# A change to a kernel

A Trainium2 kernel in raw Bass. Each change is traced through the code before it is run; then its result is given, and at the end why.

## The inputs

The reference program's inputs, by name, type and shape:

~~~text
x: float32 [1, 2048, 256]
ctx_2048: float32 [1, 1601, 512]
mask_S_fk1: float32 [2048]
mask_S_fk0: float32 [2048]
L0_xattn_Wq: float32 [256, 1024]
L0_xattn_Wk: float32 [512, 1024]
L0_xattn_Wv: float32 [512, 1024]
L0_xattn_Wo: float32 [1024, 256]
L0_xattn_bo: float32 [256]
L0_xattn_token_indices_A: int32 [2]
L0_xattn_token_indices_B: int32 [2]
L1_xattn_wq: float32 [256, 256]
L1_xattn_wk: float32 [512, 64]
L1_xattn_wv: float32 [512, 64]
L1_xattn_wo: float32 [256, 256]
L1_xattn_norm_w: float32 [256]
L2_xattn_Wq: float32 [256, 1024]
L2_xattn_Wk: float32 [512, 1024]
L2_xattn_Wv: float32 [512, 1024]
L2_xattn_Wo: float32 [1024, 256]
L2_xattn_bo: float32 [256]
L2_xattn_token_indices_A: int32 [2]
L2_xattn_token_indices_B: int32 [2]
L3_xattn_Wq: float32 [256, 1024]
L3_xattn_Wk: float32 [512, 1024]
L3_xattn_Wv: float32 [512, 1024]
L3_xattn_Wo: float32 [1024, 256]
L3_xattn_bo: float32 [256]
L3_xattn_token_indices_A: int32 [2]
L3_xattn_token_indices_B: int32 [2]
~~~

## The kernel

This version passes the check below. Parts that the changes do not touch are left out, as marked.

~~~python
from contextlib import ExitStack
import numpy as np
import concourse.bass as bass
from concourse import mybir
from concourse.alu_op_type import AluOpType as ALU
F32 = mybir.dt.float32
F32R = mybir.dt.float32r
I32 = mybir.dt.int32
ACT = mybir.ActivationFunctionType
AX = mybir.AxisListType
P128 = 128
BIG, HEADS, D = 3, 16, 64
GROUPS, D1 = 4, 16
ROUNDS = HEADS // GROUPS
NQ, NK, C, CC = 2048, 1601, 256, 512
PAIRS = HEADS // 2
QT, KT = NQ // P128, -(-NK // P128)
KREST = NK - (KT - 1) * P128
KP = NK + 1
KCH = [(0, 402), (402, 400), (802, 400), (1202, 400)]
JQ = NQ // 512
CT, CCT = C // P128, CC // P128
SUNITS = QT * len(KCH)
SUPPRESS, SCALE, EPS = 20.0, 0.125, 1e-5
NROWS = 5
NONE = 4096
SCALE1 = D1 ** -0.5
# ... lines 28 to 33 stand in the diff
SROWS = D + 4
MXROW = SROWS
# ... lines 36 to 38 left out
QUADS = BIG * PAIRS // 4
NW = BIG * PAIRS + 1
# ... lines 41 to 43 left out
def words(ap):
    return ap.bitcast(F32)
def part(n, j, parts=4):
    return range(n * j // parts, n * (j + 1) // parts)
PV = [range(t, min(t + 2, KT)) for t in range(0, KT, 2)]
STEPS = len(PV)
ROW_STEP = STEPS - 2
BEFORE_ROW = sum(len(PV[g + 1]) for g in range(ROW_STEP)) * JQ
def units(h, g):
    ahead = 0 if g + 1 < STEPS else 1
    return [(ahead, t, j) for t in PV[(g + 1) % STEPS] for j in range(JQ)] if h + ahead < HEADS else []
def s_tiles(h, g, u):
    if g >= ROW_STEP:
        v = u + (JQ * len(PV[ROW_STEP + 1]) if g > ROW_STEP else 0)
        return 2, (part(SUNITS, v, HU) if h + 2 < HEADS else range(0))
    v = JQ * sum(len(PV[i + 1]) for i in range(g)) + u
    if h + 1 >= HEADS:
        return 1, range(0)
    return 1, (part(SUNITS, v, BEFORE_ROW) if h == 0 else part(SUNITS, HU - BEFORE_ROW + v, HU))
# ... lines 63 to 78 left out
def pool_tiles(h):
    return list(range(3, KT if h + 1 < HEADS else 5))
def z_banks(H):
    return H + H // HEADS
def adds_before(tiles, H):
    return sum(2 * len(tiles(i % HEADS)) for i in range(H))
# ... lines 85 to 91 stand in the diff
        first = l * HEADS
        for q in range(QITEMS):
            out += [("s", first, i) for i in q_tiles(q)]
            if q == ROW_ITEM:
                out.append(("m", first, 0))
        for h in range(HEADS):
            for g in range(STEPS):
                for u in range(len(units(h, g))):
# ... lines 100 to 103 left out
                    ahead, tiles = s_tiles(h, g, u)
# ... lines 105 to 110 left out
RING = ring_order()
RING_AT = {k: i for i, k in enumerate(RING)}
DVE_AT = {}
for _k in RING:
    if _k[0] != "z":
        DVE_AT[_k] = len(DVE_AT) + 1
def before_order():
    out = [("c", t, 0) for t in range(KT)]
    out += [("k", 0, c) for c in range(4)]
    for qd in range(QUADS):
# ... lines 121 to 123 left out
        if qd == X_QUAD:
            out += [("x", i, 0) for i in range(QT // 2)]
# ... lines 126 to 132 stand in the diff
                if takes_row(h, g, u):
                    out.append(("m", h + 1, 0))
                if group_o_item(h, g, u) is not None:
# ... lines 136 to 142 stand in the diff
    return out + [("z", HEADS - 1, 0)] + [("o", ROUNDS - 1, i) for i in range(8)]
GRING = group_order()
# ... lines 145 to 151 stand in the diff
def attention_layers(nc, a):
    with ExitStack() as ctx:
        base = 16512
        def at(name, shape, offset, dt=F32):
            return nc.alloc_sbuf_tensor_at(name, shape, dt, offset=offset)
        def sem(name):
            return ctx.enter_context(nc.semaphore(name))
# ... lines 159 to 161 left out
        ident = at("ident", [128, 128], o)
        ones = at("ones", [128, 128], o + 512)
# ... lines 164 to 167 left out
        tok_i = at("tok_i", [NROWS, BIG, 4], o + 2624, I32)
        tok = at("tok", [NROWS, BIG, 4], o + 2688)
# ... lines 170 to 175 stand in the diff
        xacc = at("xacc", [128, CT, NQ], o)
        o += 16384
# ... lines 178 to 180 left out
        QS = [at(f"QS{b}", [128, NQ], o + 8192 * b, F32R) for b in range(3)]
        o += 3 * 8192
        QX = [at(f"QX{b}", [128, NQ], o + 8192 * b, F32R) for b in range(2)]
        o += 2 * 8192
        KS = [at(f"KS{b}", [128, KP], o + 6432 * b, F32R) for b in range(3)]
# ... lines 186 to 191 stand in the diff
        o += 2 * 6656
        P = at("P", [128, NP, JQ, 512], o)
        staging = [o + 32768 + 4096 * i for i in range(NSTG - 5)]
        xh = at("xh", [128, CT, NQ], o, F32R)
# ... lines 196 to 207 stand in the diff
        stw = [at(f"stw{i}", [128, 512], b) for i, b in enumerate(staging)]
        On = at("On", [128, NQ], o)
        Onl = at("Onl", [128, NQ], o, F32R)
        o += 8192
        Oraw = at("Oraw", [128, 2, 512], o)
        Zs = at("Zs", [128, 512], o + 4096)
        R4 = at("R4", [128, 512], o + 6144)
# ... lines 215 to 256 left out
        KG = [KS[1], KX[0], KS[0], KX[1]]
        GQ = [QX[0], QX[1], QS[2]]
        Q4hi, Q4lo = QS[0], QS[1]
        dK = dram("k_parts", (BIG * PAIRS, 2, 2, D, KP))
        dKG = dram("gk_parts", (2, 128, KP))
        dV = dram("v_tiles", (BIG * PAIRS, 128, KT, 128))
        dWq = dram("wq_parts", (BIG, 2, 128, PAIRS, CT, 128))
        dQ = dram("q_parts", (BIG * PAIRS, 2, 128, NQ))
        dExt = dram("key_rows", (BIG, NROWS, KP))
        dBias = dram("bias_rows", (2, 2, NQ))
        def bank(name):
            return ctx.enter_context(nc.psum_tensor(name, [128, 512], F32))
        ST = [bank(f"ST{i}") for i in range(3)]
        SS = [bank(f"SS{i}") for i in range(3)]
        OA, OB = bank("OA"), bank("OB")
# ... lines 272 to 278 stand in the diff
        d_wv = [sem(f"d_wv{b}") for b in range(2)]
# ... lines 280 to 283 left out
        pool_set, pool_sv, pool_vg = sem("pool_set"), sem("pool_sv"), sem("pool_vg")
# ... lines 285 to 303 left out
        dve_ss, act_z = sem("dve_ss"), sem("act_z")
        dve_m = sem("dve_m")
        pe_st, act_p, pe_pv = sem("pe_st"), sem("act_p"), sem("pe_pv")
        dve_a, pool_a = sem("dve_a"), sem("pool_a")
# ... lines 308 to 315 stand in the diff
        gpe_s, gdve_ss = sem("gpe_s"), sem("gdve_ss")
# ... lines 317 to 321 left out
        gpool_on = sem("gpool_on")
        def wait(eng, s, value):
            if value > 0:
                eng.wait_ge(s, value)
        def wait_bank(eng, at):
            if at < len(PB):
                return
            kind, n, c = BEFORE[at - len(PB)]
# ... lines 330 to 339 left out
        def wait_ring(eng, at):
            if at < len(SS):
                return
            kind, n, i = RING[at - len(SS)]
            if kind == "z":
                eng.wait_ge(act_z, z_banks(n) + i + 1)
            else:
                eng.wait_ge(dve_ss, DVE_AT[kind, n, i])
        def wait_group_ring(eng, at):
            if at < len(GS):
                return
# ... lines 351 to 361 stand in the diff
            wait(eng, dve_a, added_by(dve_tiles, H, t))
            wait(eng, pool_a, added_by(pool_tiles, H, t))
        def added_by(tiles, H, t):
            mine = tiles(H % HEADS)
            return adds_before(tiles, H) + 2 * (mine.index(t) + 1) if t in mine else 0
        def k_stored(m):
            return 32 + 64 * (m // 2) if m % 2 == 0 else 64 * (m // 2 + 1)
        def group_columns(w, first):
# ... lines 370 to 382 left out
        def _(sp):
# ... lines 384 to 569 left out
            def head(l, h):
# ... lines 571 to 573 left out
                if pair_going_out(l, h) is not None:
# ... lines 575 to 577 left out
                    max_row(H + 1)
# ... lines 579 to 584 stand in the diff
                    load_head_b(H + 3)
# ... lines 586 to 592 left out
                    load_head_qx(H + 2)
# ... lines 594 to 605 stand in the diff
                    src = (hi, lo)[r]
# ... lines 607 to 616 stand in the diff
                             words(mrow[:, :])).then_inc(gd_m, 16)
            def group_denominators(h):
                rows = Oraw[D1::QD, h % 2, :].rearrange("j (a b) -> j a b", b=D1)
                sp.wait_ge(gact_o, h + 1)
                wait(sp, gdve_r, h - 1)
                sp.dma_start(R[:, h % 2, 0:D1], rows).then_inc(gd_z, 16)
# ... lines 623 to 636 stand in the diff
                    if h > 0:
# ... lines 638 to 640 left out
                    if h + 1 < HEADS:
# ... lines 642 to 647 stand in the diff
                        sp.dma_start(gwo[:, :], a["gwo"][h // GROUPS, :, :]).then_inc(gd_wo, 16)
                    if h == HEADS - 3:
                        sp.wait_ge(gpe_q, JQ * HEADS // QHEADS)
                        for r in range(2):
                            load_wq(1, r)
                        for n in range(PAIRS, PAIRS + 2):
                            load_v(n)
                        load_wo(PAIRS)
                    sp.wait_ge(gpe_st, (h + 1) * HU)
                    if h == HEADS - 4:
                        load_head_k(HEADS)
                    if h == HEADS - 3:
# ... lines 660 to 667 stand in the diff
                load_head_kx(HEADS + 1)
# ... lines 669 to 682 left out
        def _(gp):
            gp.memset(ident[:, :], 0.0).then_inc(pool_set, 1)
            gp.wait_ge(pool_set, 1)
            gp.affine_select(out=ident[:, :], in_=ident[:, :], compare_op=ALU.not_equal, fill=1.0, base=0,
# ... lines 687 to 693 stand in the diff
            gp.wait_ge(act_g, 4)
            gp.memset(Vg[:, :, :].rearrange("p t (g d) -> p (t g) d", g=GROUPS)[:, :, D1:QD], 1.0).then_inc(pool_vg, 1)
            def divide(H, j):
                c, r, e = j // 2, slice(64 * (j % 2), 64 * (j % 2) + 64), H % 2
                if H % HEADS == HEADS - 1:
                    gp.wait_ge(dve_r, z_banks(H) + c + 1)
                else:
                    gp.wait_ge(d_r, r_spread(H))
                gp.wait_ge(act_o, 2 * H + c + 1)
                wait(gp, pe_o, 8 * (H // 2))
                wait(gp, pool_on, 4 * H + j)
                gp.tensor_tensor(On[64 * e:64 * e + 64, j * 512:(j + 1) * 512], Oraw[r, c, :], R[r, c, :], ALU.mult)\
                    .then_inc(pool_on, 1)
            def output_lo(n, j):
                q = slice(j * 512, (j + 1) * 512)
                gp.wait_ge(act_onh, 4 * split_before(n) + j + 1)
                gp.tensor_tensor(Onl[:, q], On[:, q], words(Onh[:, j % 2, :]), ALU.subtract).then_inc(pool_onl, 1)
            def head(H):
                first, l, h = adds_before(pool_tiles, H), H // HEADS, H % HEADS
                if pair_going_out(l, h) is not None:
                    for j in range(2, JQ):
                        output_lo(pair_going_out(l, h), j)
                for t in range(3, KT):
                    if t == KT - 1 and pair_ended(l, h) is not None:
# ... lines 718 to 723 stand in the diff
                        gp.wait_ge(pool_on, 4 * H - 3 + t - 7)
                    if t not in pool_tiles(H % HEADS):
                        continue
                    for c in range(2):
                        q = slice(2 * c, 2 * c + 2)
                        out = acc[H % 2][0:k, q, :]
                        gp.wait_ge(act_p, HU * H + JQ * t + 2 * c + 2)
                        if t == 3:
                            gp.wait_ge(dve_a, added_by(dve_tiles, H, 2) - 1 + c)
                        else:
                            gp.wait_ge(pool_a, first + 2 * (t - 4) + c + 1)
                        gp.tensor_tensor(out, out, P[0:k, slot(H, t), q, :], ALU.add).then_inc(pool_a, 1)
            def group_divide(h):
                g = h % GROUPS
                gp.wait_ge(gact_z, h + 1)
                if g == 0 and h > 0:
                    gp.wait_ge(gpe_o, 8 * (h // GROUPS))
                for j in range(JQ):
# ... lines 742 to 756 stand in the diff
                    i = n % QITEMS % NSTG
                    gp.wait_ge(act_qw, n + 1)
                    gp.tensor_tensor(stq[i][:, 0, :], stw[i][:, :], stq[i][:, 1, :], ALU.subtract)\
# ... lines 760 to 767 left out
        def _(pe):
            def transpose_x():
                pe.wait_ge(d_xin, 32)
                for i in range(QT // 2):
                    at = BEFORE_AT["x", i, 0]
                    wait_bank(pe, at)
                    for k in range(4):
                        t, ct = 2 * i + k // 2, k % 2
# ... lines 776 to 782 stand in the diff
                at, k = BEFORE_AT["c", t, 0], rows_of(t)
                wait_bank(pe, at)
                for ct in range(CCT):
                    last = pe.transpose(PB[at % 8][:, ct * 128:ct * 128 + k],
                                        c_land[0:k, t, ct * 128:(ct + 1) * 128], ident[0:k, 0:k])
                last.then_inc(pe_set, 1)
            pe.wait_ge(dve_cl, KT + 1)
            def project_k(m):
                pe.wait_ge(dve_wk, m + 1)
                for c, (o, w) in enumerate(KCH):
# ... lines 793 to 795 left out
                    for ct in range(CCT):
                        pe.matmul(bank, wkh[b][:, ct, :], ch[:, ct, k], start=ct == 0, stop=False)
                        pe.matmul(bank, wkh[b][:, ct, :], cl[:, ct, k], start=False, stop=False)
                        last = pe.matmul(bank, wkl[b][:, ct, :], ch[:, ct, k], start=False, stop=ct == CCT - 1)
# ... lines 800 to 933 left out
            def head(l, h):
                H = l * HEADS + h
                for g in range(STEPS):
                    for u, (on, t, j) in enumerate(units(h, g)):
# ... lines 938 to 942 left out
                        ahead, tiles = s_tiles(h, g, u)
                        for i in tiles:
                            s_tile(H + ahead, i)
                    pe.wait_ge(act_p, HU * H + JQ * (PV[g][-1] + 1))
                    for t in PV[g]:
# ... lines 948 to 952 left out
            def end(l):
                for i in range(8):
# ... lines 955 to 972 stand in the diff
                          KG[h % GROUPS][0:MROW, o:o + w], start=True, stop=True).then_inc(gpe_s, 1)
            def group_transpose_max(h):
                at = GRING_AT["m", h, 0]
                pe.wait_ge(gdve_m, h + 1)
                wait_group_ring(pe, at)
                pe.transpose(GS[at % 4][0:QT, 0:128], negm[:, :], ident[:, :]).then_inc(gpe_m, 1)
            def group_scores(h, t, j):
                n, k = HU * h + JQ * t + j, rows_of(t)
# ... lines 981 to 985 left out
            def group_values(h, t):
# ... lines 987 to 989 left out
                for j in range(JQ):
                    last = pe.matmul(OA[j * QD:j * QD + QD, :], Vg[0:k, t, g * QD:g * QD + QD],
# ... lines 992 to 998 left out
            def group_output(rnd, i):
# ... lines 1000 to 1002 left out
                if ct == 0:
                    pe.wait_ge(gpool_on, 4 * GROUPS * rnd + 4 * (GROUPS - 1) + j + 1)
# ... lines 1005 to 1007 left out
            def group_head(h):
                for g in range(STEPS):
                    for u, (on, t, j) in enumerate(units(h, g)):
# ... lines 1011 to 1013 left out
                        if group_o_item(h, g, u) is not None:
# ... lines 1015 to 1021 stand in the diff
                    for t in PV[g]:
                        group_values(h, t)
                    if takes_sums(h, g):
                        group_sums(h - 1)
# ... lines 1026 to 1044 stand in the diff
                pe.wait_ge(pool_vg, 1)
                pe.wait_ge(dve_sel, 4)
# ... lines 1047 to 1059 left out
            for t in range(QT):
                if t >= 3:
                    pe.wait_ge(dve_out, t - 2)
                for ct in range(CT):
                    last = pe.transpose(ST[t % 3][:, ct * 128:(ct + 1) * 128], xacc[:, ct, t * 128:(t + 1) * 128],
# ... lines 1065 to 1067 left out
        def _(act):
            def copy(out, in_):
                return act.activation(out, in_, ACT.Copy)
# ... lines 1071 to 1214 left out
            def head(l, h):
                H = l * HEADS + h
                for g in range(STEPS):
# ... lines 1218 to 1225 left out
                    if g == 4 and pair_ended(l, h) is not None:
                        weights_hi(pair_ended(l, h))
                    if g == STEPS - 2 and pair_ended(l, h) is not None:
                        for j in range(2):
                            output_hi(pair_ended(l, h), j)
                if h == 0:
                    wait_stored(l, range(5))
# ... lines 1233 to 1243 stand in the diff
                copy(Z2[:, h % 2, :], GS[GRING_AT["z", h, 0] % 4][:, :]).then_inc(gact_z, 1)
            def group_take_o(h):
                act.wait_ge(gpe_pv, KT * (h + 1))
                wait(act, gpe_z, h - 1)
                wait(act, gpool_on, 4 * (h - 1))
                copy(Oraw[:, h % 2, :], OA[:, :]).then_inc(gact_o, 1)
            def group_exps(h, t, j):
                n, k, at = HU * h + JQ * t + j, rows_of(t), KT * h + t
# ... lines 1252 to 1254 left out
                act.activation(PG[slot(h, t) * JQ + j][0:k, :], ST[n % 3][0:k, :], ACT.Exp, scale=SCALE1).then_inc(gact_p, 1)
            def group_head(h):
                for g in range(STEPS):
                    if takes_sums(h, g - 1):
# ... lines 1259 to 1281 stand in the diff
                for h in range(HEADS):
                    group_head(h)
# ... lines 1284 to 1291 left out
        def _(dve):
# ... lines 1293 to 1299 left out
            def split_group():
                dve.wait_ge(act_wk, 1)
                for r in range(2):
                    last = dve.tensor_tensor(group_columns(wkl[0], r * D1), group_columns(wk_raw[r], 0),
# ... lines 1304 to 1313 left out
            def split_wq(n):
                dve.wait_ge(act_wq, n + 1)
                dve.tensor_tensor(wqs_l[n % 2][:, :, :], wq_raw[n % 2][:, :, :], wqs_h[n % 2][:, :, :], ALU.subtract)\
                    .then_inc(dve_wq, 1)
            def take_k(m, chunks=range(4)):
                for c in chunks:
# ... lines 1320 to 1322 left out
                    dve.tensor_tensor(skl[m % 2][:, o:o + w], bank[:, 0:w], skh[m % 2][:, o:o + w], ALU.subtract)\
# ... lines 1324 to 1330 stand in the diff
                    dve.tensor_copy(tok[:, :, :], tok_i[:, :, :]).then_inc(dve_tok, 1)
                    dve.wait_ge(dve_tok, 1)
                    dve.tensor_scalar(tok_add[:, :, :], tok[:, :, :], 0.0, float(NK), ALU.is_lt, ALU.mult).then_inc(dve_tok, 1)
                    dve.wait_ge(dve_tok, 2)
                    dve.tensor_tensor(tok[:, :, :], tok[:, :, :], tok_add[:, :, :], ALU.add).then_inc(dve_tok, 1)
# ... lines 1336 to 1445 left out
            def head(l, h):
                H = l * HEADS + h
                for g in range(STEPS):
                    for u in range(len(units(h, g))):
# ... lines 1450 to 1453 left out
                        ahead, tiles = s_tiles(h, g, u)
# ... lines 1455 to 1458 left out
                    if h + 1 < HEADS:
                        for t in dve_tiles(h)[g:g + 1]:
                            add(H, t)
                    else:
                        for t in PV[g]:
                            if t in dve_tiles(h):
                                add(H, t)
                    if h > 0 and g == 2:
# ... lines 1467 to 1484 stand in the diff
                dve.tensor_reduce(mpart[h % 2][:, i // len(KCH), c:c + 1], GS[GRING_AT["s", h, i] % 4][:, 0:w],
                                  AX.X, ALU.max).then_inc(gdve_ss, 1)
            def group_head_max(h):
                dve.wait_ge(gdve_ss, GDVE_AT["s", h, SUNITS - 1])
                wait(dve, gpe_m, h)
                dve.tensor_reduce(negm[:, :], mpart[h % 2][:, :, :], AX.X, ALU.max, negate=True).then_inc(gdve_m, 1)
            def group_max_row(h):
                dve.wait_ge(gpe_m, h + 1)
                wait(dve, gd_m, 16 * h)
                dve.tensor_copy(mrow[:, :], GS[GRING_AT["m", h, 0] % 4][0:QT, 0:128]).then_inc(gdve_ss, 1)
            def group_reciprocals(h):
                dve.wait_ge(gd_z, 16 * (h + 1))
                wait(dve, gd_r, 16 * (h - 1))
                dve.reciprocal(R[:, h % 2, D1:2 * D1], R[:, h % 2, 0:D1]).then_inc(gdve_r, 1)
            def group_add(rnd, i):
                ct, j = i % CT, i // CT
                dve.wait_ge(gpe_o, 8 * rnd + i + 1)
                x = xacc[:, ct, j * 512:(j + 1) * 512]
                dve.tensor_tensor(x, GS[GRING_AT["o", rnd, i] % 4][:, :], x, ALU.add).then_inc(gdve_ss, 1)
            def group_head(h):
                for g in range(STEPS):
                    for u in range(len(units(h, g))):
                        if takes_row(h, g, u):
                            group_max_row(h + 1)
# ... lines 1509 to 1549 stand in the diff
                for i in range(8):
# ... lines 1551 to 1589 left out
    gwq = np.stack([quadrants(gq[:, :, r]) for r in range(ROUNDS)] + [quadrants(gq[:, :, 0])])
    gwo = np.zeros((ROUNDS, GROUPS, QD, C), f)
# ... lines 1592 to 1618 left out
~~~

## The check

Each version is built for the chip and then run in the instruction-level simulator with its race detector on. The run must end, and the outputs must be finite and agree with the reference within bounds. A version can fail by a data race, a semaphore race, a deadlock, NaN or inf, wrong values, a read of memory that it has not written, or a refusal by the build. The simulator fills memory that was never written with NaN and refuses most reads of bytes that still belong to an earlier tile.

## Change 1, to the kernel above

~~~diff
--- before.py
+++ after.py
@@ -28,6 +28,9 @@
 QD = 32
 QHEADS = 8
 MROW = 3 * QD + D1
+EARLY = 8
+Q_ORDER = (1, 2, 3, 0)
+Q_UNITS = SUNITS // JQ
 NP = 7
 HU = KT * JQ
 QITEMS = PAIRS * JQ
@@ -85,7 +88,14 @@
 def group_o_item(h, g, u):
     return 4 * g + u // 2 if h % GROUPS == 1 and h > GROUPS and g < 2 and u % 2 == 0 else None
 def group_q_item(h, g, u):
-    return 2 * g + u // 4 if h % QHEADS == QHEADS - 2 and h + 2 < HEADS and g < 2 and u % 4 == 1 else None
+    return 2 * g + u // 4 if h == GROUPS and g < 2 and u % 4 == 1 else None
+def group_split_item(h, g, u):
+    return 2 * g + u // 4 if h == QHEADS - 2 and g < 2 and u % 4 == 1 else None
+def group_tiles(h, g, u):
+    if h > 0 or g >= ROW_STEP:
+        return s_tiles(h, g, u)
+    v = JQ * sum(len(PV[i + 1]) for i in range(g)) + u
+    return 1, [EARLY + i for i in part(SUNITS - EARLY, v, BEFORE_ROW)]
 def ring_order():
     out = []
     for l in range(BIG):
@@ -126,7 +136,8 @@
         out += [("k", 1 + 4 * qd + i, c) for i in range(4) for c in range(4)]
     return out
 def group_order():
-    out = [("q", 0, j) for j in range(JQ)] + [("s", 0, i) for i in range(SUNITS)] + [("m", 0, 0)]
+    out = [("i", 0, j) for j in range(3)] + [("w", 0, 0), ("i", 0, 3)]
+    out += [("s", 0, i) for i in range(SUNITS)] + [("m", 0, 0)] + [("s", 1, i) for i in range(EARLY)]
     for h in range(HEADS):
         for g in range(STEPS):
             for u in range(len(units(h, g))):
@@ -136,7 +147,7 @@
                     out.append(("o", h // GROUPS - 1, group_o_item(h, g, u)))
                 if group_q_item(h, g, u) is not None:
                     out.append(("q", h // QHEADS + 1, group_q_item(h, g, u)))
-                ahead, tiles = s_tiles(h, g, u)
+                ahead, tiles = group_tiles(h, g, u)
                 out += [("s", h + ahead, i) for i in tiles]
             if takes_sums(h, g):
                 out.append(("z", h - 1, 0))
@@ -145,7 +156,7 @@
 GRING_AT = {k: i for i, k in enumerate(GRING)}
 GDVE_AT = {}
 for _k in GRING:
-    if _k[0] != "z":
+    if _k[0] not in "ziw":
         GDVE_AT[_k] = len(GDVE_AT) + 1
 BEFORE = before_order()
 BEFORE_AT = {k: i for i, k in enumerate(BEFORE)}
@@ -170,6 +181,7 @@
         tok_add = at("tok_add", [NROWS, BIG, 4], o + 2752)
         row_no = at("row_no", [NROWS, 8], o + 2816, I32)
         first_row = at("first_row", [NROWS, 1], o + 2848)
+        eps = at("eps", [128, 1], o + 2944)
         nw = at("nw", [128, CT], o + 2880)
         bo = at("bo", [128, BIG, CT], o + 2912)
         o += 3072
@@ -186,6 +198,8 @@
         o += 3 * 6432
         gwq = at("gwq", [128, CT, 128], o - 6432)
         gwo = at("gwo", [128, C], o - 6432 + 1024)
+        gw0 = at("gw0", [128, CT, 128], o - 6432 + 2048)
+        pick = at("pick", [128, JQ, 128], o - 6432 + 3072)
         KX = [at(f"KX{b}", [128, KP], o + 6432 * b, F32R) for b in range(2)]
         o += 2 * 6432
         Vp = [at(f"Vp{b}", [128, KT, 128], o + 6656 * b) for b in range(2)]
@@ -196,12 +210,13 @@
         xl = at("xl", [128, CT, NQ], o + 16384, F32R)
         PG = [at(f"PG{i}", [128, 512], o + 2048 * i) for i in range(NP * JQ)]
         x_out = at("x_out", [128, QT, C], o)
-        rawQ = at("rawQ", [128, NQ], o + 32768)
+        Q0 = at("Q0", [128, 512], o + 16384)
         o += 8192 * NP
         acc = [at(f"acc{b}", [128, JQ, 512], o + 8192 * b) for b in range(2)]
         wqh = at("wqh", [128, PAIRS, CT, 128], o, F32R)
         wql = at("wql", [128, PAIRS, CT, 128], o + 8192, F32R)
-        xq = at("xq", [128, CT, NQ], o)
+        inv = at("inv", [128, NQ], o)
+        Q1 = at("Q1", [128, NQ], o + 8192)
         o += 16384
         staging = [o + 4096 * i for i in range(5)] + staging
         stq = [at(f"stq{i}", [128, 2, 512], b, F32R) for i, b in enumerate(staging)]
@@ -272,7 +287,7 @@
         OAB = [OA, OB]
         PB = ST + SS + [OA, OB]
         GS = SS + [OB]
-        GB = [ST[0], ST[1], OA, OB]
+        QB = ST + [OA]
         d_xin, d_msk, d_tok, d_key = sem("d_xin"), sem("d_msk"), sem("d_tok"), sem("d_key")
         d_small = sem("d_small")
         d_wk = [sem(f"d_wk{b}") for b in range(2)]
@@ -308,8 +323,11 @@
         act_o, dve_r, d_r, pool_on = sem("act_o"), sem("dve_r"), sem("d_r"), sem("pool_on")
         pe_out, dve_out, d_out = sem("pe_out"), sem("dve_out"), sem("d_out")
         gd_k, gd_wq, gd_wo = sem("gd_k"), sem("gd_wq"), sem("gd_wo")
-        act_sq, pe_sq, dve_var = sem("act_sq"), sem("pe_sq"), sem("dve_var")
-        dve_inv, act_rms, g_xq = sem("dve_inv"), sem("act_rms"), sem("g_xq")
+        act_sq, pe_sq, act_rms, dve_inv = sem("act_sq"), sem("pe_sq"), sem("act_rms"), sem("dve_inv")
+        pe_inv, act_inv = sem("pe_inv"), sem("act_inv")
+        gd_k0, gd_w0, dve_gw, dve_pick = sem("gd_k0"), sem("gd_w0"), sem("dve_gw"), sem("dve_pick")
+        gpe_w, gdve_q0, gact_q0, gd_first = sem("gpe_w"), sem("gdve_q0"), sem("gact_q0"), sem("gd_first")
+        gdve_q, gpool_q = sem("gdve_q"), sem("gpool_q")
         pool_ones, dve_sel = sem("pool_ones"), sem("dve_sel")
         gpe_q, gact_q, gpe_o = sem("gpe_q"), sem("gact_q"), sem("gpe_o")
         gd_q, gd_m = [sem(f"gd_q{b}") for b in range(3)], sem("gd_m")
@@ -351,11 +369,18 @@
             kind, n, i = GRING[at - len(GS)]
             if kind == "z":
                 eng.wait_ge(gact_z, n + 1)
+            elif kind == "i":
+                eng.wait_ge(act_inv, i + 1)
+            elif kind == "w":
+                eng.wait_ge(gdve_q0, 1)
             else:
                 eng.wait_ge(gdve_ss, GDVE_AT[kind, n, i])
         def wait_group_q(eng, rnd):
-            for h in range(QHEADS * rnd, QHEADS * rnd + QHEADS):
-                eng.wait_ge(gd_q[h % 3], 64 * (h // 3 + 1))
+            eng.wait_ge(gd_first, 128)
+            for h in range(QHEADS * rnd + 1, QHEADS * rnd + QHEADS):
+                eng.wait_ge(gd_q[h % 3], q_stacked(h))
+        def q_stacked(h):
+            return 64 * len(range(h % 3 or 3, h + 1, 3))
         def wait_added(eng, H, t):
             if t == 0:
                 t = 1
@@ -579,6 +604,12 @@
                 elif H + 1 < end:
                     sp.wait_ge(pe_z, z_banks(H))
                     load_wq(l + 1, 0)
+                if l == 0 and h + 1 == HEADS:
+                    sp.wait_ge(pool_ones, 3)
+                    stack_k(0, gd_k0)
+                    load_gwq(0)
+                    load_gw0()
+                    sp.dma_start(gwo[:, :], a["gwo"][0, :, :]).then_inc(gd_wo, 16)
                 sp.wait_ge(pe_st, HU * (H + 1))
                 if H + 3 < end:
                     load_head_k(H + 3)
@@ -594,12 +625,24 @@
                 if h % 2 == 1 and H + 4 < end:
                     sp.wait_ge(pe_pv, KT * (H + 1))
                     load_v(H // 2 + 2)
+            def load_gw0():
+                for i in range(GROUPS):
+                    sp.dma_start(gw0[:, :, i * QD:i * QD + D1], a["gwq"][0, :, :, 0:D1]).then_inc(gd_w0, 16)
             def load_gwq(rnd):
                 for r in range(2):
                     for ct in range(CT):
                         sp.dma_start(gwq[:, ct, 64 * r:64 * r + 64].rearrange("p (g d) -> p g d", d=D1),
                                      a["gwq"][2 * rnd + r, :, ct, :].rearrange("p (g d) -> p g d", d=QD)[:, :, 0:D1])\
                             .then_inc(gd_wq, 16)
+            def stack_first(j, parts):
+                sp.wait_ge(gpool_q, Q_ORDER.index(j + parts - 1) + 1)
+                q = slice(j * 512, (j + parts) * 512)
+                for i in range(4):
+                    sp.dma_start(words(GQ[0][i * QD:i * QD + D1, q]), words((Q4hi, Q4lo)[i // 2][0:D1, q]))\
+                        .then_inc(gd_first, 16)
+            def stack_k(g, done):
+                k = slice(g * QD, g * QD + QD)
+                stack(KG[g], dKG[0, k, :], dKG[1, k, :], (0, 1, 0, 1), QD, done)
             def stack(to, hi, lo, order, height, done):
                 for i, r in enumerate(order):
                     rows = height if i < 3 else D1
@@ -607,10 +650,10 @@
                     sp.dma_start(words(to[i * QD:i * QD + rows, :]), src[0:rows, :]).then_inc(done, 16)
             def group_q(h):
                 g = h % QHEADS
-                if g == 0:
-                    sp.wait_ge(gdve_ss, GDVE_AT["q", h // QHEADS, JQ - 1])
+                if h == 1 or g == 0:
+                    sp.wait_ge(gpool_q, JQ * (h // QHEADS + 1))
                 q = slice(g * D1, g * D1 + D1)
-                stack(GQ[h % 3], words(Q4hi[q, :]), words(Q4lo[q, :]), (0, 1, 0, 1), D1, gd_q[h % 3])
+                stack(GQ[h % 3], words(Q4hi[q, :]), words(Q4lo[q, :]), (0, 0, 1, 1), D1, gd_q[h % 3])
             def group_max(h):
                 sp.wait_ge(gdve_ss, GDVE_AT["m", h, 0])
                 sp.dma_start(words(GQ[h % 3][MROW:MROW + 1, :]).rearrange("o (t p) -> o t p", p=128),
@@ -623,14 +666,13 @@
                 sp.wait_ge(gdve_r, h + 1)
                 sp.dma_start(rows, R[:, h % 2, D1:2 * D1]).then_inc(gd_r, 16)
             def group_layer():
-                sp.wait_ge(pe_st, HU * HEADS)
-                load_gwq(0)
-                sp.dma_start(gwo[:, :], a["gwo"][0, :, :]).then_inc(gd_wo, 16)
-                sp.wait_ge(pool_ones, GROUPS + 3)
-                for g in range(GROUPS):
-                    k = slice(g * QD, g * QD + QD)
-                    stack(KG[g], dKG[0, k, :], dKG[1, k, :], (0, 0, 1, 1), QD, gd_k)
-                for h in range(3):
+                sp.wait_ge(pool_ones, GROUPS + 2)
+                for g in range(1, GROUPS):
+                    stack_k(g, gd_k)
+                sp.wait_ge(pool_ones, GROUPS + 4)
+                stack_first(1, 1)
+                stack_first(2, 2)
+                for h in range(1, 3):
                     group_q(h)
                 group_max(0)
                 for h in range(HEADS):
@@ -642,6 +684,7 @@
                         group_max(h + 1)
                     if h == 0:
                         sp.wait_ge(gpe_q, JQ)
+                        sp.wait_ge(dve_gw, 1)
                         load_gwq(1)
                     if h % GROUPS == 1 and h > GROUPS:
                         sp.wait_ge(gpe_o, 8 * (h // GROUPS))
@@ -660,8 +703,8 @@
                         load_head_kx(HEADS)
                     if h == HEADS - 2:
                         load_head_k(HEADS + 2)
-                for b in range(3):
-                    sp.wait_ge(gd_q[b], 64 * len(range(b, HEADS, 3)))
+                for h in range(HEADS - 3, HEADS):
+                    sp.wait_ge(gd_q[h % 3], q_stacked(h))
                 for H in range(HEADS, HEADS + 3):
                     load_head_b(H)
                 group_denominators(HEADS - 1)
@@ -687,7 +730,8 @@
                              pattern=[[-1, 128]], channel_multiplier=1).then_inc(pool_set, 1)
             gp.memset(ones[:, :], 1.0).then_inc(pool_set, 1)
             gp.iota(row_no[:, 0:1], [[0, 1]], base=0, channel_multiplier=1).then_inc(pool_set, 1)
-            gp.wait_ge(pool_set, 4)
+            gp.memset(eps[:, :], EPS).then_inc(pool_set, 1)
+            gp.wait_ge(pool_set, 5)
             gp.wait_ge(d_bias, 32)
             gp.memset(sv[64:128, :, KT - 1, :], 0.0).then_inc(pool_sv, 1)
             gp.wait_ge(pool_sv, 1)
@@ -718,6 +762,14 @@
                         for j in range(2):
                             output_lo(pair_ended(l, h), j)
                     k = rows_of(t)
+                    if H == HEADS - 1 and t == 5:
+                        gp.wait_ge(pe_st, HU * (HEADS - 1))
+                        gp.wait_ge(pool_a, first + 2 * len(pool_tiles(HEADS - 1)))
+                        gp.memset(gw0[:, :, :], 0.0).then_inc(pool_ones, 1)
+                        gp.memset(words(GQ[0][:, :]), 0.0).then_inc(pool_ones, 1)
+                        gp.wait_ge(pool_ones, 2)
+                        gp.memset(words(KG[0][3 * QD:4 * QD, :]), 1.0).then_inc(pool_ones, 1)
+                        gp.wait_ge(pool_ones, 3)
                     if H % HEADS > 0 and t in (7, 8, 9, 10):
                         gp.wait_ge(pool_a, first + 2 * min(t - 3, len(pool_tiles(H % HEADS))))
                         divide(H - 1, t - 7)
@@ -742,15 +794,27 @@
                     q = slice(j * QD, j * QD + QD)
                     gp.tensor_tensor(On[g * QD:g * QD + QD, j * 512:(j + 1) * 512], Oraw[q, h % 2, :], Z2[q, h % 2, :],
                                      ALU.mult).then_inc(gpool_on, 1)
+            def q_lo(whole, n, j):
+                q = slice(j * 512, (j + 1) * 512)
+                gp.wait_ge(gact_q, n + 1)
+                gp.tensor_tensor(Q4lo[:, q], whole[:, q], words(Q4hi[:, q]), ALU.subtract).then_inc(gpool_q, 1)
             def group_layer():
                 gp.wait_ge(pe_st, HU * HEADS)
                 gp.wait_ge(pool_on, 4 * HEADS)
-                for k in KG:
+                for k in KG[1:]:
                     gp.memset(words(k[3 * QD:4 * QD, :]), 1.0).then_inc(pool_ones, 1)
-                gp.wait_ge(pool_ones, GROUPS)
-                for q in GQ:
+                gp.wait_ge(pool_ones, GROUPS + 2)
+                for q in GQ[1:]:
                     gp.memset(words(q[:, :]), 0.0).then_inc(pool_ones, 1)
+                for n in range(JQ):
+                    q_lo(On, n, Q_ORDER[n])
+                gp.wait_ge(gpool_q, JQ)
                 for h in range(HEADS):
+                    if h == QHEADS - 2:
+                        gp.wait_ge(gpool_on, JQ * h)
+                        for j in range(JQ):
+                            q_lo(Q1, JQ + j, j)
+                        gp.wait_ge(gpool_q, 2 * JQ)
                     group_divide(h)
             for l in range(BIG):
                 for n in range(QITEMS * l, QITEMS * (l + 1)):
@@ -776,7 +840,7 @@
                         last = pe.transpose(PB[at % 8][:, k * 128:(k + 1) * 128],
                                             x_land[t // 8][:, t % 8, ct * 128:(ct + 1) * 128], ident[:, :])
                     last.then_inc(pe_x, 1)
-            pe.wait_ge(pool_set, 4)
+            pe.wait_ge(pool_set, 5)
             for t in range(KT):
                 if t % 4 == 0:
                     pe.wait_ge(d_c[t // 4], 16)
@@ -955,18 +1019,29 @@
                     last_output(l * PAIRS + PAIRS - 1, i)
             def group_project(rnd, j):
                 at = GRING_AT["q", rnd, j]
-                pe.wait_ge(gd_wq, 64 * (rnd + 1))
-                if rnd == 0:
-                    pe.wait_ge(g_xq, j + 1)
+                pe.wait_ge(dve_gw, rnd + 1)
                 wait_group_ring(pe, at)
                 for ct in range(CT):
-                    last = pe.matmul(GS[at % 4][:, :], gwq[:, ct, :], xq[:, ct, j * 512:(j + 1) * 512],
+                    last = pe.matmul(GS[at % 4][:, :], gwq[:, ct, :], xacc[:, ct, j * 512:(j + 1) * 512],
+                                     start=ct == 0, stop=ct == CT - 1)
+                last.then_inc(gpe_q, 1)
+            def first_project(j):
+                pe.wait_ge(dve_gw, 1)
+                pe.wait_ge(dve_ss, DVE_AT["o", PAIRS - 1, CT * j + CT - 1])
+                for ct in range(CT):
+                    last = pe.matmul(QB[j][:, :], gwq[:, ct, :], xacc[:, ct, j * 512:(j + 1) * 512],
                                      start=ct == 0, stop=ct == CT - 1)
                 last.then_inc(gpe_q, 1)
             def group_s(h, i):
                 at = GRING_AT["s", h, i]
-                if i == 0:
-                    pe.wait_ge(gd_q[h % 3], 64 * (h // 3 + 1))
+                if h > 0 and i == 0:
+                    pe.wait_ge(gd_k, 16 * 4 * (GROUPS - 1))
+                    pe.wait_ge(gd_q[h % 3], q_stacked(h))
+                if h == 0 and i == 0:
+                    pe.wait_ge(gd_k0, 16 * 4)
+                    pe.wait_ge(gdve_q0, 2)
+                if h == 0 and i in (Q_UNITS, 2 * Q_UNITS):
+                    pe.wait_ge(gd_first, 64 * (i // Q_UNITS))
                 wait_group_ring(pe, at)
                 qt, (o, w) = i // len(KCH), KCH[i % len(KCH)]
                 pe.matmul(GS[at % 4][:, 0:w], GQ[h % 3][0:MROW, qt * 128:(qt + 1) * 128],
@@ -1015,7 +1090,7 @@
                             group_output(h // GROUPS - 1, group_o_item(h, g, u))
                         if group_q_item(h, g, u) is not None:
                             group_project(h // QHEADS + 1, group_q_item(h, g, u))
-                        ahead, tiles = s_tiles(h, g, u)
+                        ahead, tiles = group_tiles(h, g, u)
                         for i in tiles:
                             group_s(h + ahead, i)
                     pe.wait_ge(gact_p, HU * h + JQ * (PV[g][-1] + 1))
@@ -1026,19 +1101,33 @@
             def group_layer():
                 pe.wait_ge(act_p, HU * HEADS)
                 pe.wait_ge(act_o, 2 * HEADS)
+                first_project(0)
+                pe.wait_ge(act_sq, CT * JQ)
+                for ct in range(CT):
+                    for j in range(JQ):
+                        last = pe.matmul(OA[j * QD:j * QD + QD, :], ones[:, 0:QD], PG[CT * j + ct][:, :],
+                                         start=ct == 0, stop=ct == CT - 1)
+                last.then_inc(pe_sq, 1)
+                pe.wait_ge(dve_gw, 1)
+                for ct in range(CT):
+                    last = pe.matmul(OB[:, :], gw0[:, ct, :], xacc[:, ct, 0:512], start=ct == 0, stop=ct == CT - 1)
+                last.then_inc(gpe_w, 1)
+                first_project(1)
+                first_project(2)
+                pe.wait_ge(act_rms, 1)
+                first_project(3)
+                pe.wait_ge(dve_pick, JQ)
+                pe.wait_ge(dve_inv, 1)
                 for j in range(JQ):
-                    pe.wait_ge(act_sq, j + 1)
-                    for ct in range(CT):
-                        last = pe.matmul(GB[j][:, :], ones[:, :], PG[2 * j + ct][:, :], start=ct == 0, stop=ct == CT - 1)
-                    last.then_inc(pe_sq, 1)
-                pe.wait_ge(dve_ss, DVE_AT["o", PAIRS - 1, 7])
-                pe.wait_ge(dve_var, JQ)
-                for j in range(JQ):
-                    group_project(0, j)
-                pe.wait_ge(gd_k, 16 * 4 * GROUPS)
+                    at = GRING_AT["i", 0, j]
+                    wait_group_ring(pe, at)
+                    pe.matmul(GS[at % 4][:, :], pick[:, j, :], R4[:, :], start=True, stop=True).then_inc(pe_inv, 1)
                 for i in range(SUNITS):
                     group_s(0, i)
                 group_transpose_max(0)
+                for i in range(EARLY):
+                    group_s(1, i)
+                pe.wait_ge(gdve_q, JQ)
                 for t in PV[0]:
                     for j in range(JQ):
                         group_scores(0, t, j)
@@ -1233,11 +1322,21 @@
                 if h + 1 == HEADS:
                     take_last_z(H)
                 take_o(H)
-            def group_hi(rnd, j):
-                act.wait_ge(gpe_q, 4 * rnd + j + 1)
-                if rnd > 0 and j == 0:
-                    wait_group_q(act, rnd - 1)
-                copy(Q4hi[:, j * 512:(j + 1) * 512], GS[GRING_AT["q", rnd, j] % 4][:, :]).then_inc(gact_q, 1)
+            def group_hi(whole, n, j):
+                if n < JQ:
+                    act.wait_ge(gdve_q, n + 1)
+                else:
+                    act.wait_ge(gdve_ss, GDVE_AT["q", 1, j])
+                if n == JQ:
+                    wait_group_q(act, 0)
+                copy(Q4hi[:, j * 512:(j + 1) * 512], whole[:, j * 512:(j + 1) * 512]).then_inc(gact_q, 1)
+            def take_inv(j):
+                act.wait_ge(pe_inv, j + 1)
+                copy(inv[:, j * 512:(j + 1) * 512], GS[GRING_AT["i", 0, j] % 4][:, :]).then_inc(act_inv, 1)
+            def first_hi():
+                act.wait_ge(gdve_q0, 1)
+                act.wait_ge(pool_ones, 3)
+                copy(GQ[0][:, 0:512], Q0[:, :]).then_inc(gact_q0, 1)
             def group_take_z(h):
                 act.wait_ge(gpe_z, h + 1)
                 wait(act, gpool_on, 4 * (h - 1))
@@ -1259,23 +1358,27 @@
                         group_take_z(h - 1)
                     for u, (on, t, j) in enumerate(units(h, g)):
                         group_exps(h + on, t, j)
-                        if group_q_item(h, g, u) is not None:
-                            group_hi(h // QHEADS + 1, group_q_item(h, g, u))
+                        if group_split_item(h, g, u) is not None:
+                            group_hi(Q1, JQ + group_split_item(h, g, u), group_split_item(h, g, u))
                 group_take_o(h)
             def group_layer():
                 act.wait_ge(pe_pv, KT * HEADS)
                 act.wait_ge(pe_z, z_banks(HEADS))
-                for j in range(JQ):
-                    act.wait_ge(dve_ss, DVE_AT["o", PAIRS - 1, 2 * j + 1])
-                    for ct in range(CT):
-                        last = act.activation(PG[2 * j + ct][:, :], xacc[:, ct, j * 512:(j + 1) * 512], ACT.Square)
-                    last.then_inc(act_sq, 1)
-                for j in range(JQ):
-                    q = slice(j * 512, (j + 1) * 512)
-                    act.wait_ge(dve_inv, j + 1)
-                    act.activation(On[:, q], On[:, q], ACT.Sqrt).then_inc(act_rms, 1)
-                for j in range(JQ):
-                    group_hi(0, j)
+                for i in range(CT * JQ):
+                    act.wait_ge(dve_ss, DVE_AT["o", PAIRS - 1, i])
+                    act.activation(PG[i][:, :], xacc[:, i % CT, i // CT * 512:i // CT * 512 + 512], ACT.Square)\
+                        .then_inc(act_sq, 1)
+                act.wait_ge(pe_sq, 1)
+                act.wait_ge(dve_r, z_banks(HEADS))
+                act.activation(Zs[:, :], OA[:, :], ACT.Sqrt, scale=1.0 / C, bias=eps[:, 0:1]).then_inc(act_rms, 1)
+                take_inv(0)
+                take_inv(1)
+                first_hi()
+                take_inv(2)
+                group_hi(On, 0, Q_ORDER[0])
+                take_inv(3)
+                for n in range(1, JQ):
+                    group_hi(On, n, Q_ORDER[n])
                 for t in PV[0]:
                     for j in range(JQ):
                         group_exps(0, t, j)
@@ -1324,7 +1427,7 @@
                         .then_inc(dve_k, 1)
             def key_rows(l):
                 if l == 0:
-                    dve.wait_ge(pool_set, 4)
+                    dve.wait_ge(pool_set, 5)
                     dve.wait_ge(d_tok, 16 * BIG)
                     dve.wait_ge(d_key, 16)
                     dve.tensor_scalar(first_row[:, :], row_no[:, 0:1], 0.0, None, ALU.is_equal)
@@ -1467,18 +1570,40 @@
                         reciprocals(H - 1)
                     if g == 4 and pair_ended(l, h) is not None:
                         weights_lo(pair_ended(l, h))
+            def scale_gwq():
+                for ct in range(CT):
+                    last = dve.tensor_scalar(gwq[:, ct, :], gwq[:, ct, :], nw[:, ct:ct + 1], None, ALU.mult)
+                return last
+            def group_weights():
+                dve.wait_ge(d_small, 16 * (BIG + 1))
+                dve.wait_ge(pe_st, HU * (HEADS - 1))
+                for j in range(JQ):
+                    dve.tensor_scalar(pick[:, j, :], ones[:, :], ident[:, j * QD:j * QD + 1], None, ALU.mult)\
+                        .then_inc(dve_pick, 1)
+                dve.wait_ge(gd_w0, 64)
+                for ct in range(CT):
+                    dve.tensor_scalar(gw0[:, ct, :], gw0[:, ct, :], nw[:, ct:ct + 1], None, ALU.mult)
+                dve.wait_ge(gd_wq, 64)
+                scale_gwq().then_inc(dve_gw, 1)
             def end(l):
                 H, n = l * HEADS + HEADS - 1, l * PAIRS + PAIRS - 1
+                if l == 0:
+                    group_weights()
                 for c in range(2):
                     last_reciprocals(H, c)
                 for i in range(8):
                     add_output(n, i)
                     if l == 1 and i % 2 == 1 and i > 1:
                         split_x(l + 1, (i - 3) // 2)
-            def group_lo(rnd, j):
+            def scaled(j):
                 q = slice(j * 512, (j + 1) * 512)
-                dve.wait_ge(gact_q, 4 * rnd + j + 1)
-                dve.tensor_tensor(Q4lo[:, q], GS[GRING_AT["q", rnd, j] % 4][:, :], Q4hi[:, q], ALU.subtract).then_inc(gdve_ss, 1)
+                dve.wait_ge(gpe_q, j + 1)
+                dve.wait_ge(act_inv, j + 1)
+                dve.tensor_tensor(On[:, q], QB[j][:, :], inv[:, q], ALU.mult).then_inc(gdve_q, 1)
+            def scaled_next(j):
+                q = slice(j * 512, (j + 1) * 512)
+                dve.wait_ge(gpe_q, JQ + j + 1)
+                dve.tensor_tensor(Q1[:, q], GS[GRING_AT["q", 1, j] % 4][:, :], inv[:, q], ALU.mult).then_inc(gdve_ss, 1)
             def group_s_max(h, i):
                 w, c = KCH[i % len(KCH)][1], i % len(KCH)
                 dve.wait_ge(gpe_s, h * SUNITS + i + 1)
@@ -1509,41 +1634,39 @@
                         if group_o_item(h, g, u) is not None:
                             group_add(h // GROUPS - 1, group_o_item(h, g, u))
                         if group_q_item(h, g, u) is not None:
-                            group_lo(h // QHEADS + 1, group_q_item(h, g, u))
-                        ahead, tiles = s_tiles(h, g, u)
+                            scaled_next(group_q_item(h, g, u))
+                        ahead, tiles = group_tiles(h, g, u)
                         for i in tiles:
                             group_s_max(h + ahead, i)
                     if g == ROW_STEP - 1 and h + 1 < HEADS:
                         group_head_max(h + 1)
                     if g == 0 and h > 0:
                         group_reciprocals(h - 1)
+                    if g == 0 and h == GROUPS - 1:
+                        dve.wait_ge(gd_wq, 128)
+                        scale_gwq().then_inc(dve_gw, 1)
             def group_layer():
+                dve.wait_ge(act_rms, 1)
+                dve.reciprocal(R4[:, :], Zs[:, :]).then_inc(dve_inv, 1)
+                dve.wait_ge(pool_on, 4 * HEADS)
                 for j in range(GROUPS):
                     dve.tensor_scalar(sel[:, j * QD:(j + 1) * QD], ones[:, 0:QD], ident[:, j * QD + D1:j * QD + D1 + 1],
                                       None, ALU.mult).then_inc(dve_sel, 1)
-                dve.wait_ge(d_small, 64)
-                def scaled(j):
-                    q = slice(j * 512, (j + 1) * 512)
-                    dve.wait_ge(act_rms, j + 1)
-                    for ct in range(CT):
-                        last = dve.scalar_tensor_tensor(xq[:, ct, q], xacc[:, ct, q], nw[:, ct:ct + 1], On[:, q],
-                                                        ALU.mult, ALU.mult)
-                    last.then_inc(g_xq, 1)
-                for j in range(JQ):
-                    q = slice(j * 512, (j + 1) * 512)
-                    dve.wait_ge(pe_sq, j + 1)
-                    dve.tensor_scalar(rawQ[:, q], GB[j][:, :], 1.0 / C, EPS, ALU.mult, ALU.add).then_inc(dve_var, 1)
-                    dve.wait_ge(dve_var, j + 1)
-                    dve.reciprocal(On[:, q], rawQ[:, q]).then_inc(dve_inv, 1)
-                    if j > 0:
-                        scaled(j - 1)
-                scaled(JQ - 1)
-                for j in range(JQ):
-                    group_lo(0, j)
+                dve.wait_ge(gpe_w, 1)
+                dve.wait_ge(act_inv, 1)
+                dve.tensor_tensor(Q0[:, :], OB[:, :], inv[:, 0:512], ALU.mult).then_inc(gdve_q0, 1)
+                scaled(1)
+                dve.wait_ge(gact_q0, 1)
+                dve.tensor_tensor(GQ[0][64:128, 0:512], Q0[64:128, :], GQ[0][64:128, 0:512], ALU.subtract)\
+                    .then_inc(gdve_q0, 1)
                 for i in range(SUNITS):
+                    if i in (4, 8, 12):
+                        scaled(Q_ORDER[i // 4])
                     group_s_max(0, i)
                 group_head_max(0)
                 group_max_row(0)
+                for i in range(EARLY):
+                    group_s_max(1, i)
                 for h in range(HEADS):
                     group_head(h)
                 group_reciprocals(HEADS - 1)
~~~

### Trace

1. Hunks in order.
 - Constants EARLY=8, Q_ORDER=(1,2,3,0), Q_UNITS=64//4=16. Projection items move to h==4, split items to h==6, and `group_tiles` moves eight S tiles of head 1 forward.
 - GRING begins i0,i1,i2,w,i3, then 64 s items, m, and 8 s items of head 1. `GDVE_AT` skips z, i and w.
 - New SBUF: eps, gw0, pick, Q0 (PG[8]'s bytes), inv and Q1 (the acc bytes). rawQ and xq go. QB=ST+[OA].
 - New semaphores, among them gd_first, gd_k0, gd_w0, gdve_q, gpool_q.
 - SP: early loads in head 15, `stack_first`, swapped stacking orders, new waits.
 - Pool: eps memset, early memsets in head 15, `q_lo`.
 - PE: projection from xacc, squares summed into OA quadrants, pick matmuls into GS.
 - ACT: sqrt with bias, `take_inv`, `first_hi`, `group_hi` from SBUF.
 - DVE: scaled weights, `scaled`, `scaled_next`, GQ[0] lo rows.

2. Space. eps is at 2944..2948, after bo (2912+24=2936) and below 3072. In KS[2], gwq takes 0..1024, gwo ..2048, gw0 ..3072 and pick ..5120, under 6408. inv and Q1 fill exactly the 16384 acc bytes. Q0 at 16384 is PG[8], and the squares use PG[0..7] only. No overlap within this set.

3. Are the early writes of head 15 onto live buffers? KS[2] and QX[0] belong to head 14, KS[1] to head 13. Pool runs `gp.wait_ge(pe_st, HU * (HEADS - 1))`, which covers all scores through head 14, before it touches gw0, GQ[0] and KG[0]. SP waits pool_ones 3 before the loads. Pool later counts 3+3=6=GROUPS+2, then 8=GROUPS+4. The counts agree.

4. pool_set grows to 5, and the printed waiters (Pool, PE, DVE) say 5. Does ACT read eps unordered? It reads it after pe_sq, behind PE's own wait for 5. Closed.

5. Values in the stacks. K order (0,1,0,1) against Q order (0,0,1,1) gives hi·hi, lo·hi, hi·lo and lo·lo, all four products. For GQ[0], `first_hi` writes hi in all 128 rows and DVE replaces rows 64..127 by Q0 minus hi, so blocks 2 and 3 are lo. Both inputs of that DVE instruction start at partition 64. Rows outside the D1 slices are zero, since gw0 was cleared.

6. RMS. PG[CT*j+ct] is the square of xacc chunk j, half ct, and OA quadrant j holds the sum. Each quadrant opens with its own start and the bits are per quadrant, so no sum is cleared by another. Zs becomes sqrt(sum/256+eps), R4 its reciprocal, and pick j copies row 32j to all rows. `act.wait_ge(dve_r, z_banks(HEADS))`, value 17, frees Zs.

7. PSUM. first_project(3) writes OA after act_rms 1, when the sqrt has read it. OB is written by the w item after act_o 32. Ring: i3 at position 4 needs act_inv 1; s0, s1, s2, s3 need act_inv 2, act_inv 3, gdve_q0 1, act_inv 4. ST and OA are read by `scaled`, and PE waits `gdve_q, JQ` before the first scores. No bank conflict appears.

8. Startup cycle? DVE waits for gd_w0 and gd_wq in `end(0)`. SP issues those after pool_ones 3, and Pool needs its adds of tiles 3 and 4, pe_st and, ahead of these, act_onh for two `output_lo`. Later, `scaled(1)` needs gpe_q 2 and act_inv 2, and neither needs a later DVE step. `scaled(2)`, `scaled(3)`, `scaled(0)` fall before s_max 4, 8 and 12, all below i=16, where PE first waits for the stack. No cycle here.

9. gd_first. `stack_first(1, 1)` waits gpool_q ≥ 0+1=1 and issues four DMAs, 4·16=64 increments. `stack_first(2, 2)` waits gpool_q ≥ index(3)+1=3 and issues four more, to 128. PE waits 64 at i=16 and 128 at i=32. Can the wait for 64 be met by increments of the second batch? SP has no wait on gd_first between the batches. Does gpool_q 3 imply the first batch landed? It comes from q_lo for chunk 3, after gact_q 3, gdve_q 3, and `scaled(3)` before s_max 8. That chain needs only about S tiles 0..7, which read columns 0..511, and PE meets gd_first first at i=16. Nothing in it depends on a gd_first increment.

10. So all eight DMAs can be in flight on one semaphore. The Trainium skill's page on DMA says completion is not FIFO per issuing engine, and that two DMAs in flight sharing a semaphore let an early wait pass on the later one's engine completions. Example: by whole DMAs, three first-batch ones give 48 and one second-batch one gives 16, total 64; on the chip, engines already ahead in the second batch can fill the count while part of a 16-row block of columns 512..1023 is still missing. PE would then read `GQ[0][0:MROW, 512:640]` during that write. The order on the SP queue does not close this. The final 128 is sound, being the whole total.

11. Other shared DMA semaphores. gd_wq reaches 128 only after `sp.wait_ge(gpe_q, JQ)` and `dve_gw` 1, and DVE had waited for 64. gd_k is waited at its printed total 192, and gd_k0 and gd_w0 at their totals of 64. gd_q is split over three semaphores, and q_stacked(1)=64, q_stacked(3)=64, q_stacked(4)=128 match the issues. gd_first alone has an intermediate threshold with nothing between the batches.

12. Round 1. `scaled_next` at h=4 uses gwq after dve_gw 2. ACT splits at h=6 after `wait_group_q(act, 0)`, and Pool follows gact_q. Q1 and inv are overwritten by `load_wq(1, r)` at h=13; SP has passed gpool_q 8 for head 8's stack. Whether group_q(8) precedes the denominators of head 5 in SP's loop rests on omitted lines and is not judged.

13. Weighing. Addresses, algebra and banks close. The remaining fault is PE's wait `gd_first >= 64`, which increments of either DMA batch can meet. It arises in the first S pass of the group layer, before any possible consequence in the values. The forecast is a semaphore race; the uncertainty lies in how strictly the detector treats DMAs from one queue.

Verdict before the run: it fails with a semaphore race (chance of passing: 27 in 100).

### Result

The version failed with a semaphore race.

~~~text
SemaphoreRace: SP (I-1162) increments semaphore 212:gd_first from 64 to 80 and is not ordered after PE (I-15754)'s wait for it >= 64, which can be met by SP (I-1157) (incremented it to 16), SP (I-1158) (incremented it to 32), SP (I-1159) (incremented it to 48), SP (I-1160) (incremented it to 64) and also by SP (I-1158) (incremented it to 32), SP (I-1159) (incremented it to 48), SP (I-1160) (incremented it to 64) and this update: on hardware the wait may pass after either.
~~~

## Trying a fix

Steps 9 and 10 found it: PE's wait for `gd_first` 64 can pass on SP I-1158 to I-1160 plus the fifth DMA, I-1162 (64 to 80), without I-1157. SP must collect the first 64 before `stack_first(2, 2)` issues anything.

~~~diff
--- before.py
+++ after.py
@@ -672,4 +672,5 @@
                 sp.wait_ge(pool_ones, GROUPS + 4)
                 stack_first(1, 1)
+                sp.wait_ge(gd_first, 64)
                 stack_first(2, 2)
                 for h in range(1, 3):
~~~

Increments 80 to 128 now follow the four that PE counts, so 64 means that the first batch has landed. SP's new wait needs only DMAs it has already issued, so it adds no cycle; totals and space stay. The remaining risk is a second fault behind the first, likely around `gpool_q` 8 and the denominators of head 5, whose order rests on left-out lines. Chance of passing: 80 in 100.

The patched version passed the check.

The run confirms that the detector accepts `gd_first` once SP waits for 64 between the batches, and that no second fault showed, so the forecast's concern about `gpool_q` 8, which rested on left-out lines, did not come true in this check; the patched version was not run on a chip. The patch cures the fault. It gives up the overlap of the two batches, and puts `group_q(1)` and what follows on SP behind the landing of the first batch.

## Why change 1 failed

A partial count on a semaphore proves that a batch has landed only if every other increment is ordered after the wait or after the increments that it counted. The Trainium skill's DMA page gives the reason: completion is not FIFO per issuing engine. Before the change head 0 had one batch of four DMAs on `gd_q[0]`, awaited whole at i = 0.

The hazard is real on hardware: PE could read `GQ[0][0:MROW, 512:640]` while a 16-row block is still in flight, giving wrong S tiles, from which `group_s_max` takes the maxima (not run).

The trace in hindsight. The forecast was right. Step 9 decided it, by finding that `gpool_q` 3 does not depend on the first batch landing; step 10's arithmetic is the one that the message repeats. Step 9 gives too wide a range: S tiles 0..7 read columns 0..255 of `GQ[0]`, and 0..511 are those of tiles 0..15; its conclusion does not change. Step 12 has a slip: `scaled_next` reads the PSUM bank and `inv`, while it is PE's `group_project` that uses `gwq` after `dve_gw` 2. Step 12 also left the order of `group_q(8)` against the denominators of head 5 to omitted lines. The patched version's pass settles, for the checker, that doubt and the space, ring and startup checks. The failure message itself settles the closing doubt about how strictly the detector treats DMAs from one queue.

To carry over. When a stacking or load is split into batches so that a consumer can start early on a partial DMA count, check that the issuer cannot start the next batch on that semaphore until the earlier one is known to have landed. Order on the issuing queue does not supply this.
